# A change to a kernel

A Trainium2 kernel in raw Bass. Each change is traced through the code before it is run; then its result is given, and at the end why.

## The inputs

From the reference program:

~~~python
kernel_name = 'mk_seq_preln_d2_jaxref_r4_7ef2dd'
~~~

The reference program's inputs, by name, type and shape:

~~~text
L0_attn_x: float32 [16, 512, 256]
L0_attn_w_lhs: float32 [1, 1, 256]
L0_attn_w_rhs: float32 [1, 1, 256]
L0_ffn_kernel: bfloat16 [256, 256]
L0_ffn_input_scale: float32 [1]
L0_ffn_kernel_scale: float32 [1]
L0_ffn_bias: bfloat16 [256]
L1_attn_norm_w: float32 [256]
L1_attn_norm_b: float32 [256]
L1_attn_in_proj_w: float32 [1024, 256]
L1_attn_in_proj_b: float32 [1024]
L1_attn_conv_w: float32 [512, 1, 4]
L1_attn_conv_b: float32 [512]
L1_attn_x_proj_w: float32 [32, 512]
L1_attn_x_proj_b: float32 [32]
L1_attn_dt_proj_w: float32 [512, 512]
L1_attn_dt_proj_b: float32 [512]
L1_attn_A_log: float32 [512, 16]
L1_attn_D_param: float32 [512]
L1_attn_out_proj_w: float32 [256, 512]
L1_attn_out_proj_b: float32 [256]
L1_ffn_gate_w: float32 [8, 256]
L1_ffn_experts_gate_up: float32 [8, 704, 256]
L1_ffn_experts_down: float32 [8, 256, 352]
L1_ffn_shared_gate_w: float32 [704, 256]
L1_ffn_shared_up_w: float32 [704, 256]
L1_ffn_shared_down_w: float32 [256, 704]
L1_ffn_shared_expert_gate_w: float32 [1, 256]
~~~

## The kernel

This version passes the check below. Parts that the changes do not touch are left out, as marked.

~~~python
import concourse.bass as bass
from concourse import mybir
from contextlib import ExitStack
NB, T, D = 16, 512, 256
P = 128
TT = T // P
DC = D // P
DI = 512
MC = DI // P
NS = 16
TAPS = 4
E, I, SI = 8, 352, 704
NT = NB * TT
SLOTS_T = NT * 2 + E
# ... lines 15 to 19 left out
u32 = mybir.dt.uint32
# ... lines 21 to 23 left out
class Banks:
    def __init__(self, tensors, full):
        self.tensors, self.full = tensors, full
        self.fills, self.last = [0] * len(full), [None] * len(full)
        self.uses = {}
    def add(self, name, bank, *readers):
        self.uses[name] = (bank, self.fills[bank], self.last[bank], readers)
        self.fills[bank] += 1
        self.last[bank] = name
    def may_fill(self, eng, name, b, done, before):
        bank, _, last, _ = self.uses[name]
        if last:
            for sem, i in self.uses[last][3]:
                done(eng, sem, b, i)
        else:
            for sem, _ in self.uses[self.last[bank]][3]:
                before(eng, sem, b)
    def filled(self, eng, name, b):
        bank, fills = self.uses[name][:2]
        eng.wait_ge(self.full[bank], b * self.fills[bank] + 2 + fills)
    def fill_sem(self, name):
        return self.full[self.uses[name][0]]
    def __getitem__(self, name):
        return self.tensors[self.uses[name][0]]
# ... lines 48 to 53 stand in the diff
    top = ExitStack()
    with top:
        def psb(name, shape, dt=fp32):
            return top.enter_context(nc.sbuf_tensor(name, shape, dt))
        taken = []
        def sem(name):
            taken.append(nc.alloc_semaphore(name=name))
            return taken[-1]
        ident = psb("ident", [P, P])
        identb = psb("identb", [P, P], bf16)
        oh = psb("oh", [P, 2, NT, E])
        topw = psb("topw", [P, NT, 2])
        sharew = psb("sharew", [P, NT])
        banks = [top.enter_context(nc.psum_tensor(f"bank{k}", [P, 512], fp32)) for k in range(8)]
# ... lines 68 to 74 stand in the diff
        def sb(name, shape, dt=fp32):
            return ctx.enter_context(nc.sbuf_tensor(name, shape, dt))
        w_in = sb("w_in", [P, DC, 2 * DI])
        w_dt = sb("w_dt", [P, MC, DI])
        w_x = sb("w_x", [P, MC, 2 * NS])
        w_out = sb("w_out", [P, MC, D])
        w_gate = sb("w_gate", [P, DC, E + 1])
        kern = sb("kern", [P, DC, D], bf16)
        kq = sb("kq", [P, DC, D], bf16)
# ... lines 84 to 86 left out
        fbias = sb("fbias", [P, D], bf16)
# ... lines 88 to 95 left out
        half, eps = sb("half", [P, TT]), sb("eps", [P, TT])
# ... lines 97 to 142 left out
        sems = {}
# ... lines 144 to 150 left out
        def S(name):
            name = PLACE.get(name, (name,))[0]
            if name not in sems:
                sems[name] = sem(name)
            return sems[name]
# ... lines 156 to 172 left out
        def done(eng, name, b, i=None):
# ... lines 174 to 176 left out
            eng.wait_ge(S(name), b * (n * k) + k * (2 + i))
        def before(eng, name, b, i=0):
# ... lines 179 to 182 left out
            eng.wait_ge(S(name), b * (n * k) + k * (1 + i))
        front = Banks(banks[0:3], [sem(f"front_full{k}") for k in range(3)])
        late = Banks(banks[3:4], [sem("late_full")])
        scan = Banks(banks[4:6], [sem(f"scan_full{k}") for k in range(2)])
# ... lines 187 to 230 left out
        w_loaded, a_loaded, zero_ready, xs_zeroed = sem("w_loaded"), sem("a_loaded"), sem("zero_ready"), sem("xs_zeroed")
        waited = sem("waited")
        id_zero, id_ready, iota_ready = sem("id_zero"), sem("id_ready"), sem("iota_ready")
        consts, kq_chain, amat_ready = sem("consts"), sem("kq_chain"), sem("amat_ready")
# ... lines 235 to 243 left out
        def ap(t):
            return t if isinstance(t, bass.AP) else t[tuple(slice(None) for _ in t.shape)]
        def start_at_one(eng, names, bank_sems=()):
            for name in names:
                eng.sem_inc(S(name), UNIT.get(name, 1))
            for s in bank_sems:
                eng.sem_inc(s, 1)
        block = ctx.enter_context(nc.Block())
        @block.sync
        def _(sp_):
# ... lines 254 to 259 left out
            xs_v = xs_d.rearrange("(g p) d -> p g d", p=P)
            for g in range(0, SLOTS_T, 2):
                sp_.dma_start(xs_v[:, g:g + 2, :], zero[:, :].rearrange("p (g d) -> p g d", g=2)).then_inc(xs_zeroed, 16)
            x_v = a["x"].rearrange("b (j p) d -> p (b j) d", p=P)
            x3_v, x4_v = (d.rearrange("(g p) d -> p g d", p=P) for d in (x3_d, x4_d))
            def load(b):
                before(sp_, "base_ready", b)
                sp_.dma_start(x[:, :, :], x_v[:, bass.ds(b * TT, TT), :]).then_inc(S("x_loaded"), 16)
            def rows(b, states):
# ... lines 269 to 272 left out
            def store(b, par):
                done(sp_, "x3_ready", b)
                sp_.dma_start(x3_v[:, bass.ds(b * TT, TT), :], base3[:, par, :, :]).then_inc(S("x3_stored"), 16)
                done(sp_, "x4_ready", b)
                sp_.dma_start(x4_v[:, bass.ds(b * TT, TT), :], x4[:, :, :]).then_inc(S("x4_stored"), 16)
            def turn(b, par, with_late=True, with_front=True):
                if with_front:
                    load(b + 1)
                done(sp_, "b_stored", b)
                rows(b, range(0, NS // 2))
                if with_late:
                    store(b - 1, 1 - par)
                rows(b, range(NS // 2, NS))
# ... lines 286 to 292 left out
            sp_.wait_ge(S("x3_stored"), 16 * (NB + 1))
            sp_.wait_ge(S("x4_stored"), 16 * (NB + 1))
            sp_.wait_ge(xs_zeroed, 16 * (SLOTS_T // 2))
        @block.gpsimd
        def _(pool):
            g = nc.gpsimd
            g.memset(zero[:, :], 0.0).then_inc(zero_ready, 1)
            g.memset(half[:, :], -0.5).then_inc(zero_ready, 1)
            g.memset(eps[:, :], EPS).then_inc(zero_ready, 1)
            g.memset(ident[:, :], 0.0).then_inc(id_zero, 1)
# ... lines 303 to 310 left out
            def rstd_of(b, n, mvn):
                done(pool, f"mv{n}", b)
                g.tensor_tensor(ve[:, mvn, :], mv[:, mvn, :, 1], eps[:, :], ALU.add).then_inc(S(f"ve{n}"), 1)
# ... lines 314 to 364 left out
        def _(act):
# ... lines 366 to 369 left out
            def front_of(b, par):
# ... lines 371 to 389 left out
                for k in range(2):
                    front.filled(act, f"ffn{k}", b)
                    f(yb[:, 2 * k:2 * k + 2, :], front[f"ffn{k}"][:, :].rearrange("p (j d) -> p j d", j=2), ACT.Copy,
                      scale=s_both[:, 0:1]).then_inc(S("yb_ready"), 1)
                yield AT["r4T"]
                for c in range(DC):
                    front.filled(act, f"r4T{c}", b)
                    f(r4T[:, c, :], front[f"r4T{c}"][:, :], ACT.Identity, bias=nb_[:, c:c + 1],
                      scale=nw[:, c:c + 1]).then_inc(S("r4T_ready"), 1)
# ... lines 399 to 447 left out
        def _(dve):
# ... lines 449 to 578 left out
            def late_of(b, par):
                for m in range(MC):
# ... lines 581 to 587 left out
                    v.tensor_tensor(zs[:, par, m, :], y2[:, m % 2, :], zs[:, par, m, :], ALU.mult).then_inc(S("y3_ready"), 1)
                for k in range(2):
# ... lines 590 to 594 left out
                    v.tensor_tensor(x3, late[f"out{k}"][:, :].rearrange("p (j d) -> p j d", j=2), x3, ALU.add).then_inc(S("x3_ready"), 1)
# ... lines 596 to 603 left out
                v.tensor_copy(lg[:, :, :], late["logit"][:, 0:TT * (E + 1)].rearrange("p (t e) -> p t e", e=E + 1)).then_inc(S("lg_ready"), 1)
                done(dve, "lg_ready", b)
                v.tensor_reduce(lmax[:, :], lg[:, :, 0:E], AX.X, ALU.max).then_inc(S("lmax_ready"), 1)
# ... lines 607 to 611 left out
                v.tensor_reduce(lsum[:, :], lexp[:, :, :], AX.X, ALU.add).then_inc(S("lsum_ready"), 1)
# ... lines 613 to 619 left out
                dve.sem_inc(waited, 1)
# ... lines 621 to 624 left out
                dve.sem_inc(waited, 1)
# ... lines 626 to 640 left out
                v.tensor_scalar(sg1[:, :], sg[:, :], 1.0, None, ALU.add).then_inc(S("sg1_ready"), 1)
# ... lines 642 to 644 left out
                v.tensor_copy(sharew[:, bass.ds(b * TT, TT)], sg2[:, :]).then_inc(S("routed"), 1)
            def scans(b, par, streams):
                def add_state(s, t):
                    scan.filled(dve, f"hT{s}.{t}", b)
                    hT, c = scan[f"hT{s}.{t}"], cT[:, par, t, s:s + 1]
                    if s == 0:
                        v.tensor_scalar(acc[:, t, :], hT[:, :], c, None, ALU.mult).then_inc(S("acc_ready"), 1)
                    else:
                        done(dve, "acc_ready", b, (s - 1) * TT + t)
                        v.scalar_tensor_tensor(acc[:, t, :], hT[:, :], c, acc[:, t, :], ALU.mult, ALU.add).then_inc(S("acc_ready"), 1)
# ... lines 655 to 671 left out
        def _(pe):
            mm, tr = nc.tensor.matmul, nc.tensor.transpose
# ... lines 674 to 797 left out
            def scans(b, par, streams):
                def transpose_state(s, t):
                    if t == 0:
                        done(pe, "scan_done", b, s * MC + MC - 1)
                    scan.may_fill(pe, f"hT{s}.{t}", b, done, before)
                    for m in range(MC):
                        last = tr(scan[f"hT{s}.{t}"][:, m * P:(m + 1) * P], h[:, s % 2, m, t * P:(t + 1) * P], ident[:, :])
                    last.then_inc(scan.fill_sem(f"hT{s}.{t}"), 1)
# ... lines 806 to 808 left out
                        for t in ((0, 1), (2,), (3,), ())[m]:
                            transpose_state(s - 1, t)
                    issue(streams, n)
                for t in range(TT):
# ... lines 813 to 819 stand in the diff
            return ctx.enter_context(nc.sbuf_tensor(name, shape, dt))
        def sems(name):
            return [sem(f"{name}{k}") for k in range(2)]
        IC = [(0, 128), (128, 128), (256, 96)]
        SC = [(c * P, min(P, SI - c * P)) for c in range((SI + P - 1) // P)]
        ND = 4
        w_gu = sb("w_gu", [P, E, DC, 2 * I])
        w_dn = sb("w_dn", [P, E, len(IC), D])
        w_su = sb("w_su", [P, DC, 2 * SI])
        w_sd = sb("w_sd", [P, len(SC), D])
        tri = sb("tri", [P, P])
        ones = sb("ones", [P, NT])
# ... lines 832 to 841 left out
        pos = sb("pos", [P, 2, NT], u32)
        tstart = sb("tstart", [1, SLOTS_T])
        eid, eidi = sb("eid", [1, SLOTS_T]), sb("eidi", [1, SLOTS_T], i32)
        idx = sb("idx", [P, ND, 2], u32)
        xrow = sb("xrow", [P, ND, D])
        w_loaded, w_sloaded = sem("ew_loaded"), sem("sw_loaded")
        waited = sem("waited_")
        tri_made, ones_made, tst_made, both_made = sem("tri_made"), sem("ones_made"), sem("tst_made"), sem("both_made")
        counted, chain, pos_ready = sem("counted"), sem("pos_chain"), sem("pos_ready")
        row_in = [sem(f"row_in{k}") for k in range(ND)]
        idx_copied = [sem(f"idx_copied{k}") for k in range(ND)]
        row_free = [sem(f"row_free{k}") for k in range(ND)]
        dispatched = [sem(f"dispatched{k}") for k in range(ND)]
        xe, xeT = sb("xe", [P, 2, D]), sb("xeT", [P, 2, DC, P])
        gt, gg, hh = sb("gt", [P, 2, I]), sb("gg", [P, 2, I]), sb("hh", [P, 2, I])
        hT = sb("hT", [P, 2, len(IC), P])
        ye = sb("ye", [P, 2, D])
# ... lines 859 to 894 stand in the diff
            def _(pool):
                g = nc.gpsimd
                g.memset(tri[:, :], 1.0).then_inc(ones_made, 1)
                g.memset(ones[:, :], 1.0).then_inc(ones_made, 1)
                g.memset(ones_p[:, :], 1.0).then_inc(ones_made, 1)
                pool.wait_ge(ones_made, 3)
                g.affine_select(out=tri[:, :], in_=tri[:, :], compare_op=ALU.is_gt, fill=0.0, base=0,
                                pattern=[[1, P]], channel_multiplier=-1).then_inc(tri_made, 1)
                g.iota(tstart[:, :], pattern=[[P, SLOTS_T]], base=0, channel_multiplier=0,
                       allow_small_or_imprecise_dtypes=True).then_inc(tst_made, 1)
                pool.wait_ge(pos_ready, 1)
                with pool.Fori(0, NT // ND) as t:
                    for k in range(ND):
                        pool.wait_ge(row_in[k], t * 16 + 16)
                        for w in range(2):
                            last = g.tensor_copy(idx[:, k, w:w + 1], pos[:, w, bass.ds(t * ND + k, 1)])
                        last.then_inc(idx_copied[k], 1)
                        pool.wait_ge(idx_copied[k], t + 1)
                        pool.sem_inc(waited, 1)
                        for w in range(2):
                            g.indirect_dma_start(xs_d, bass.IndirectOffsetOnAxis(idx[:, k, w:w + 1], 0), xrow[:, k, :], None)\
                                .then_inc(dispatched[k], 16)
                    for k in range(ND):
                        pool.wait_ge(dispatched[k], t * 32 + 32)
                        pool.sem_inc(row_free[k], 1)
            @block.tensor
            def _(pe):
                pe.wait_ge(both_made, 1)
                pe.wait_ge(tri_made, 1)
# ... lines 924 to 929 stand in the diff
                n = [0]
                def link(ins):
                    n[0] += 1
                    ins.then_inc(chain, 1)
                    dve.wait_ge(chain, n[0])
                v.tensor_tensor(both[:, :, :], oh[:, 0, :, :], oh[:, 1, :, :], ALU.add).then_inc(both_made, 1)
                dve.wait_ge(counted, 2)
                dve.wait_ge(ones_made, 3)
                link(v.tensor_copy(cnt[:, :, :], banks[1][:, :].rearrange("p (t e) -> p t e", e=E)))
                for e in range(E):
                    last = v.tensor_tensor_scan(run[:, :, e], ones[:, :], cnt[:, :, e], 0.0, ALU.mult, ALU.add)
                link(last)
                link(v.tensor_scalar(padf[:, :], run[:, NT - 1, :], float(P - 1), None, ALU.add))
                link(v.tensor_copy(padi[:, :], padf[:, :]))
                link(v.tensor_scalar(padi[:, :], padi[:, :], -P, None, ALU.bitwise_and))
                link(v.tensor_copy(padded[:, :], padi[:, :]))
                link(v.tensor_tensor_scan(ends[:, :], ones[:, 0:E], padded[:, :], 0.0, ALU.mult, ALU.add))
                link(v.tensor_tensor(offs[:, :], ends[:, :], padded[:, :], ALU.subtract))
                link(v.tensor_tensor(slot[:, :, :], run[:, :, :], cnt[:, :, :], ALU.subtract))
                link(v.tensor_tensor(slot[:, :, :], slot[:, :, :], banks[0][:, :].rearrange("p (t e) -> p t e", e=E), ALU.add))
                link(v.tensor_tensor(slot[:, :, :], slot[:, :, :], offs[:, :].unsqueeze(1).broadcast_to([P, NT, E]), ALU.add))
                for w in range(2):
                    link(v.tensor_tensor(prod[:, :, :], slot[:, :, :], oh[:, w, :, :], ALU.mult))
                    link(v.tensor_reduce(posf[:, w, :], prod[:, :, :], AX.X, ALU.add))
                v.tensor_copy(pos[:, :, :], posf[:, :, :]).then_inc(pos_ready, 1)
                dve.wait_ge(tst_made, 1)
                link(v.tensor_scalar(eid[:, :], tstart[:, :], ends[0:1, 0:1], None, ALU.is_ge))
# ... lines 957 to 964 stand in the diff
                for k in range(2):
                    for s in freeing:
                        sp_.sem_inc(s[k], 1)
                    sp_.sem_inc(ye_out[k], 16)
                with sp_.Fori(0, SLOTS_T // 2) as t:
# ... lines 970 to 1023 stand in the diff
            def _(dve):
                v = nc.vector
                with dve.Fori(0, SLOTS_T // 2) as t:
                    for k in range(2):
                        dve.wait_ge(gt_ready[k], t + 2)
                        v.scalar_tensor_tensor(gg[:, k, :], gt[:, k, :], 1.0, banks[2 * k][:, 0:I], ALU.add, ALU.mult)\
                            .then_inc(gg_ready[k], 1)
                        dve.wait_ge(gg_ready[k], t + 2)
# ... lines 1032 to 1148 stand in the diff
           L1_attn_norm_w, L1_attn_norm_b, L1_attn_in_proj_w, L1_attn_in_proj_b, L1_attn_conv_w, L1_attn_conv_b,
           L1_attn_x_proj_w, L1_attn_x_proj_b, L1_attn_dt_proj_w, L1_attn_dt_proj_b, L1_attn_A_log, L1_attn_D_param,
           L1_attn_out_proj_w, L1_attn_out_proj_b, L1_ffn_gate_w, L1_ffn_experts_gate_up, L1_ffn_experts_down,
           L1_ffn_shared_gate_w, L1_ffn_shared_up_w, L1_ffn_shared_down_w, L1_ffn_shared_expert_gate_w):
# ... lines 1153 to 1157 left out
    def column(vec):
        return np.asarray(vec).reshape(-1, P).T
    given = dict(
# ... lines 1161 to 1168 left out
        s_g=t(L1_ffn_shared_gate_w), s_u=t(L1_ffn_shared_up_w), s_dn=t(L1_ffn_shared_down_w))
# ... lines 1170 to 1179 left out
~~~

## The check

Each version is built for the chip and then run in the instruction-level simulator with its race detector on. The run must end, and the outputs must be finite and agree with the reference within bounds. A version can fail by a data race, a semaphore race, a deadlock, NaN or inf, wrong values, a read of memory that it has not written, or a refusal by the build. The simulator fills memory that was never written with NaN and refuses most reads of bytes that still belong to an earlier tile. The race detector takes semaphore waits and drains, with what follows from them, as order. Queue order serves between TensorE's matmuls and transposes, except in the row-tile case below; on another engine it does not order a compute instruction's write after an earlier compute instruction's read, whatever the distance. It also counts as data races, when nothing orders them, two engines on one PSUM bank and 32-partition quadrant, reads included; two matmuls from different row tiles of one tiling mode into one bank and quadrant; and two Pool instructions in which different Q7 cores both read or both write the same 16 partitions, the cores being counted from each operand's start partition. A wait on an engine's compute instruction covers its earlier compute instructions. Most reads of SBUF or PSUM bytes last written under another tensor's name are refused, padding included.

## Change 1, to the kernel above

~~~diff
--- before.py
+++ after.py
@@ -48,6 +48,7 @@
 def build(nc, a, out):
     x3_d = nc.dram_tensor("x3_scratch", (NB * T, D), fp32, kind="Internal").ap()
     x4_d = nc.dram_tensor("x4_scratch", (NB * T, D), fp32, kind="Internal").ap()
+    base_d = nc.dram_tensor("base_scratch", (NB * T, D), fp32, kind="Internal").ap()
     bd = nc.dram_tensor("b_scratch", (NB * NS, T), fp32, kind="Internal").ap()
     xs_d = nc.dram_tensor("slots_in", (SLOTS_T * P, D), fp32, kind="Internal").ap()
     ys_d = nc.dram_tensor("slots_out", (SLOTS_T * P, D), fp32, kind="Internal").ap()
@@ -68,7 +69,7 @@
         layers(nc, sem, a, ident, identb, oh, topw, sharew, banks, x3_d, x4_d, bd, xs_d)
         nc.clear_and_free_semaphores(taken)
         nc.all_engine_barrier()
-        experts(nc, sem, a, out, ident, oh, topw, sharew, banks, x3_d, x4_d, xs_d, ys_d)
+        experts(nc, sem, a, out, ident, oh, topw, sharew, banks, x3_d, x4_d, base_d, xs_d, ys_d)
 def layers(nc, sem, a, ident, identb, oh, topw, sharew, banks, x3_d, x4_d, bd, xs_d):
     ctx = ExitStack()
     with ctx:
@@ -813,7 +814,7 @@
                     transpose_state(NS - 1, t)
                 issue(streams, END - 1)
             turns(pe, scans, front_of, late_of)
-def experts(nc, sem, a, out, ident, oh, topw, sharew, banks, x3_d, x4_d, xs_d, ys_d):
+def experts(nc, sem, a, out, ident, oh, topw, sharew, banks, x3_d, x4_d, base_d, xs_d, ys_d):
     ctx = ExitStack()
     with ctx:
         def sb(name, shape, dt=fp32):
@@ -859,36 +860,58 @@
         xe_in, xe_T, xeT_ready = sems("xe_in"), sems("xe_T"), sems("xeT_ready")
         g_full, u_full, gt_ready, gg_ready, hh_ready = sems("g_full"), sems("u_full"), sems("gt_ready"), sems("gg_ready"), sems("hh_ready")
         h_T, hT_ready, y_full, ye_ready, ye_out = sems("h_T"), sems("hT_ready"), sems("y_full"), sems("ye_ready"), sems("ye_out")
-        xs, x3s, xsT = sb("xs", [P, 2, D]), sb("x3s", [P, 2, D]), sb("xsT", [P, 2, DC, P])
-        sht, shg = sb("sht", [P, 2, len(SC), P]), sb("shg", [P, 2, len(SC), P])
-        shh = sb("shh", [P, 2, len(SC), P])
-        ids = sb("ids", [P, 2, 2], u32)
-        y1s, y2s = sb("y1s", [P, 2, D]), sb("y2s", [P, 2, D])
-        s1, s2, s3, fin = sb("s1", [P, 2, D]), sb("s2", [P, 2, D]), sb("s3", [P, 2, D]), sb("fin", [P, 2, D])
-        rows_in, ids_ready, y1_in, y2_in = sems("rows_in"), sems("ids_ready"), sems("y1_in"), sems("y2_in")
-        xs_T, xsT_ready = sems("xs_T"), sems("xsT_ready")
-        sg_full, sht_ready, shg_ready, su_full, shh_ready, sd_full = (sem(n) for n in (
-            "sg_full", "sht_ready", "shg_ready", "su_full", "shh_ready", "sd_full"))
-        s1_ready, s2_ready, s3_ready, fin_ready, stored = (sems(n) for n in (
-            "s1_ready", "s2_ready", "s3_ready", "fin_ready", "stored"))
+        xs, x3s, xsT = sb("xs", [P, 2, D]), sb("x3s", [P, 2, 2, D]), sb("xsT", [P, 2, 2, DC, P])
+        sht, shg = sb("sht", [P, len(SC), 2, P]), sb("shg", [P, len(SC), 2, P])
+        shh = sb("shh", [P, 2, len(SC), 2, P])
+        sbase = sb("sbase", [P, 2, D])
+        xs_in, x3s_in = sems("xs_in"), sems("x3s_in")
+        xs_T, xsT_ready, sg_full, sht_ready, shg_ready, su_full, shh_ready, sd_full, sbase_ready, sbase_out = (sem(n) for n in (
+            "xs_T", "xsT_ready", "sg_full", "sht_ready", "shg_ready", "su_full", "shh_ready", "sd_full", "sbase_ready", "sbase_out"))
+        ids = sb("ids", [P, ND, 2], u32)
+        bse, y1s, y2s, s1, fin = (sb(n, [P, ND, D]) for n in ("bse", "y1s", "y2s", "s1", "fin"))
+        ids_ready, base_in, y1_in, y2_in, s1_ready, fin_ready, stored = (
+            [sem(f"{n}{k}") for k in range(ND)] for n in ("ids_ready", "base_in", "y1_in", "y2_in", "s1_ready", "fin_ready", "stored"))
+        PAIRS = NT // 2
+        x3_v, x4_v, base_v = (d.rearrange("(g p) d -> p g d", p=P) for d in (x3_d, x4_d, base_d))
+        def pair_turns(eng, first, turn, last):
+            first()
+            with eng.Fori(0, PAIRS // 2 - 1) as t:
+                turn(t * 2 + 1, 1, t)
+                turn(t * 2 + 2, 0, t + 1)
+            last()
+        PIECES = [(j, 0, P, 2) for j in range(len(SC) // 2 - 1)] + [(len(SC) // 2 - 1, 0, P, 1), (len(SC) // 2 - 1, 1, SC[-1][1], 1)]
+        def piece(buf, j, at, rows, n):
+            return buf[0:rows, 2 * j + at:2 * j + at + n, :, :].rearrange("p n k t -> p (n k t)")
+        def in_bank(bank, at, rows, n):
+            return bank[0:rows, at * 2 * P:(at + n) * 2 * P]
         with nc.Block() as block:
             @block.sync
             def _(sp_):
+                for half, name in enumerate(("s_g", "s_u")):
+                    sp_.dma_start(w_su[:, :, half * SI:(half + 1) * SI], a[name].rearrange("(c p) n -> p c n", p=P)).then_inc(w_sloaded, 16)
+                for k, (at, size) in enumerate(SC):
+                    sp_.dma_start(w_sd[0:size, k, :], a["s_dn"][at:at + size, :]).then_inc(w_sloaded, 16)
                 gu_v = a["e_gu"].rearrange("e (c p) n -> e p c n", p=P)
                 for e in range(E):
                     sp_.dma_start(w_gu[:, e, :, :], gu_v[e, :, :, :]).then_inc(w_loaded, 16)
                     for k, (at, size) in enumerate(IC):
                         sp_.dma_start(w_dn[0:size, e, k, :], a["e_dn"][e, at:at + size, :]).then_inc(w_loaded, 16)
-                for half, name in enumerate(("s_g", "s_u")):
-                    sp_.dma_start(w_su[:, :, half * SI:(half + 1) * SI], a[name].rearrange("(c p) n -> p c n", p=P)).then_inc(w_sloaded, 16)
-                for k, (at, size) in enumerate(SC):
-                    sp_.dma_start(w_sd[0:size, k, :], a["s_dn"][at:at + size, :]).then_inc(w_sloaded, 16)
                 for k in range(ND):
                     sp_.sem_inc(row_free[k], 1)
+                for s in (xs_T, xsT_ready, shg_ready, shh_ready):
+                    sp_.sem_inc(s, 1)
+                sp_.sem_inc(sbase_ready, 2)
+                sp_.sem_inc(sbase_out, 16)
                 with sp_.Fori(0, NT // ND) as t:
-                    for k in range(ND):
-                        sp_.wait_ge(row_free[k], t + 1)
-                        sp_.dma_start(xrow[:, k, :], x4_d[bass.ds((t * ND + k) * P, P), :]).then_inc(row_in[k], 16)
+                    for q in range(2):
+                        for k in (2 * q, 2 * q + 1):
+                            sp_.wait_ge(row_free[k], t + 1)
+                            sp_.dma_start(xrow[:, k, :], x4_d[bass.ds((t * ND + k) * P, P), :]).then_inc(row_in[k], 16)
+                        p = t * 2 + q
+                        sp_.wait_ge(xs_T, p + 1)
+                        sp_.dma_start(xs[:, :, :], x4_v[:, bass.ds(p * 2, 2), :]).then_inc(xs_in[q], 16)
+                        sp_.wait_ge(sbase_ready, p + 1)
+                        sp_.dma_start(x3s[:, q, :, :], x3_v[:, bass.ds(p * 2, 2), :]).then_inc(x3s_in[q], 16)
                 sp_.wait_ge(w_loaded, 16 * E * (1 + len(IC)))
                 sp_.wait_ge(w_sloaded, 16 * (2 + len(SC)))
             @block.gpsimd
@@ -924,6 +947,77 @@
                 bf = both[:, :, :].rearrange("p t e -> p (t e)")
                 nc.tensor.matmul(banks[0][:, :], tri[:, :], bf, start=True, stop=True).then_inc(counted, 1)
                 nc.tensor.matmul(banks[1][:, :], ones_p[:, :], bf, start=True, stop=True).then_inc(counted, 1)
+                mm, tr = nc.tensor.matmul, nc.tensor.transpose
+                pe.wait_ge(w_sloaded, 16 * (2 + len(SC)))
+                pe.wait_ge(pos_ready, 1)
+                def rows_in(p, par, i):
+                    pe.wait_ge(xs_in[par], i * 16 + 16)
+                    pe.wait_ge(xsT_ready, p + 1)
+                    for k in range(2):
+                        for c in range(DC):
+                            last = tr(banks[6][:, (k * DC + c) * P:(k * DC + c + 1) * P], xs[:, k, c * P:(c + 1) * P], ident[:, :])
+                    last.then_inc(xs_T, 1)
+                def gate_up(p, par):
+                    pe.wait_ge(xsT_ready, p + 2)
+                    for half, full, read in ((0, sg_full, shg_ready), (1, su_full, shh_ready)):
+                        pe.wait_ge(read, p + 1)
+                        for n, (at, size) in enumerate(SC):
+                            for c in range(DC):
+                                last = mm(banks[half * 3 + n // 2][0:size, (n % 2) * 2 * P:(n % 2 + 1) * 2 * P],
+                                          w_su[:, c, half * SI + at:half * SI + at + size],
+                                          xsT[:, par, :, c, :], start=c == 0, stop=c == DC - 1)
+                            if n % 2:
+                                last.then_inc(full, 1)
+                def down(p, par):
+                    pe.wait_ge(shh_ready, p + 2)
+                    pe.wait_ge(sbase_ready, p + 2)
+                    for k in range(2):
+                        for n, (at, size) in enumerate(SC):
+                            last = mm(banks[7][:, k * D:(k + 1) * D], shh[0:size, par, n, k, :], w_sd[0:size, n, :],
+                                      start=n == 0, stop=n == len(SC) - 1)
+                    last.then_inc(sd_full, 1)
+                def first():
+                    rows_in(0, 0, 0)
+                    gate_up(0, 0)
+                    rows_in(1, 1, 0)
+                def turn(p, par, i):
+                    gate_up(p, par)
+                    rows_in(p + 1, 1 - par, i + par)
+                    down(p - 1, 1 - par)
+                def last_():
+                    gate_up(PAIRS - 1, 1)
+                    down(PAIRS - 2, 0)
+                    down(PAIRS - 1, 1)
+                pair_turns(pe, first, turn, last_)
+            @block.scalar
+            def _(act):
+                f = nc.scalar.activation
+                def gate(p):
+                    for j, at, rows, n in PIECES:
+                        act.wait_ge(sg_full, p * 3 + j + 1)
+                        last = f(piece(sht, j, at, rows, n), in_bank(banks[j], at, rows, n), ACT.Tanh, scale=0.5)
+                        if at or n == 2:
+                            last.then_inc(sht_ready, 1)
+                def rows_in(p, par):
+                    act.wait_ge(xs_T, p + 2)
+                    f(xsT[:, par, :, :, :], banks[6][:, :].rearrange("p (k c t) -> p k c t", k=2, c=DC), ACT.Copy).then_inc(xsT_ready, 1)
+                def store(p):
+                    act.wait_ge(sbase_ready, p + 3)
+                    act.dma_start(base_v[:, bass.ds(p * 2, 2), :], sbase[:, :, :]).then_inc(sbase_out, 16)
+                def first():
+                    rows_in(0, 0)
+                    gate(0)
+                    rows_in(1, 1)
+                def turn(p, par, i):
+                    gate(p)
+                    rows_in(p + 1, 1 - par)
+                    store(p - 1)
+                def last_():
+                    gate(PAIRS - 1)
+                    store(PAIRS - 2)
+                    store(PAIRS - 1)
+                pair_turns(act, first, turn, last_)
+                act.wait_ge(sbase_out, 16 * (PAIRS + 1))
             @block.vector
             def _(dve):
                 v = nc.vector
@@ -957,8 +1051,38 @@
                 for e in range(1, E - 1):
                     link(v.scalar_tensor_tensor(eid[:, :], tstart[:, :], ends[0:1, e:e + 1], eid[:, :], ALU.is_ge, ALU.add))
                 link(v.tensor_copy(eidi[:, :], eid[:, :]))
+                def hidden(p, par):
+                    dve.wait_ge(shh_ready, p + 1)
+                    for j, at, rows, n in PIECES:
+                        dve.wait_ge(sht_ready, p * 3 + j + 1)
+                        last = v.scalar_tensor_tensor(piece(shg, j, at, rows, n), piece(sht, j, at, rows, n), 1.0,
+                                                      in_bank(banks[j], at, rows, n), ALU.add, ALU.mult)
+                    last.then_inc(shg_ready, 1)
+                    dve.wait_ge(shg_ready, p + 2)
+                    for j, at, rows, n in PIECES:
+                        dve.wait_ge(su_full, p * 3 + j + 1)
+                        last = v.scalar_tensor_tensor(piece(shh[:, par], j, at, rows, n), piece(shg, j, at, rows, n), 0.5,
+                                                      in_bank(banks[3 + j], at, rows, n), ALU.mult, ALU.mult)
+                    last.then_inc(shh_ready, 1)
+                def base(p, par, i):
+                    dve.wait_ge(sd_full, p + 1)
+                    dve.wait_ge(x3s_in[par], i * 16 + 16)
+                    dve.wait_ge(sbase_out, p * 16 + 16)
+                    for k in range(2):
+                        last = v.scalar_tensor_tensor(sbase[:, k, :], banks[7][:, k * D:(k + 1) * D], sharew[:, bass.ds(p * 2 + k, 1)],
+                                                      x3s[:, par, k, :], ALU.mult, ALU.add)
+                    last.then_inc(sbase_ready, 1)
+                def first():
+                    hidden(0, 0)
+                def turn(p, par, i):
+                    hidden(p, par)
+                    base(p - 1, 1 - par, i if par else i - 1)
+                def last_():
+                    hidden(PAIRS - 1, 1)
+                    base(PAIRS - 2, 0, PAIRS // 2 - 1)
+                    base(PAIRS - 1, 1, PAIRS // 2 - 1)
+                pair_turns(dve, first, turn, last_)
         freeing = (xeT_ready, gg_ready, hh_ready, hT_ready, ye_ready, xe_T, h_T, y_full, gt_ready)
-        xs_v, ys_v = (d.rearrange("(g p) d -> g p d", p=P) for d in (xs_d, ys_d))
         with nc.Block() as block:
             @block.sync
             def _(sp_):
@@ -970,54 +1094,99 @@
                     for k in range(2):
                         sp_.wait_ge(xe_T[k], t + 1)
                         sp_.dma_start(xe[:, k, :], xs_d[bass.ds((t * 2 + k) * P, P), :]).then_inc(xe_in[k], 16)
+            def expert_turns(eng, first, turn, last):
+                first()
+                with eng.Fori(0, SLOTS_T // 2 - 1) as t:
+                    turn(here=(1, t), after=(0, t + 1), behind=(0, t))
+                    turn(here=(0, t + 1), after=(1, t + 1), behind=(1, t))
+                last()
+            LAST = SLOTS_T // 2 - 1
             @block.tensor
             def _(pe):
                 mm, tr = nc.tensor.matmul, nc.tensor.transpose
-                with pe.Fori(0, SLOTS_T // 2) as t:
-                    for k in range(2):
-                        e = pe.value_load(eidi[0:1, bass.ds(t * 2 + k, 1)], min_val=0, max_val=E - 1)
-                        pe.wait_ge(xe_in[k], t * 16 + 16)
-                        pe.wait_ge(ye_ready[k], t + 1)
+                def expert_of(k, i):
+                    return pe.value_load(eidi[0:1, bass.ds(i * 2 + k, 1)], min_val=0, max_val=E - 1)
+                def rows_in(k, i):
+                    pe.wait_ge(xe_in[k], i * 16 + 16)
+                    pe.wait_ge(ye_ready[k], i + 1)
+                    for c in range(DC):
+                        last = tr(banks[4 + k][:, c * P:(c + 1) * P], xe[:, k, c * P:(c + 1) * P], ident[:, :])
+                    last.then_inc(xe_T[k], 1)
+                def gate_up(k, i):
+                    e = expert_of(k, i)
+                    pe.wait_ge(xeT_ready[k], i + 2)
+                    pe.wait_ge(hh_ready[k], i + 1)
+                    for half, full in ((0, g_full), (1, u_full)):
                         for c in range(DC):
-                            last = tr(banks[4 + k][:, c * P:(c + 1) * P], xe[:, k, c * P:(c + 1) * P], ident[:, :])
-                        last.then_inc(xe_T[k], 1)
-                        pe.wait_ge(xeT_ready[k], t + 2)
-                        pe.wait_ge(hh_ready[k], t + 1)
-                        for half, full in ((0, g_full), (1, u_full)):
-                            for c in range(DC):
-                                last = mm(banks[2 * k + half][:, 0:I], xeT[:, k, c, :],
-                                          w_gu[:, bass.ds(e, 1), c, half * I:(half + 1) * I].rearrange("p a n -> p (a n)"),
-                                          start=c == 0, stop=c == DC - 1)
-                            last.then_inc(full[k], 1)
-                        pe.wait_ge(hh_ready[k], t + 2)
-                        pe.wait_ge(hT_ready[k], t + 1)
-                        for n, (at, size) in enumerate(IC):
-                            last = tr(banks[6 + k][0:size, n * P:(n + 1) * P], hh[:, k, at:at + size], ident[:, :])
-                        last.then_inc(h_T[k], 1)
-                        pe.wait_ge(hT_ready[k], t + 2)
-                        for n, (at, size) in enumerate(IC):
-                            last = mm(banks[4 + k][:, 0:D], hT[0:size, k, n, :],
-                                      w_dn[0:size, bass.ds(e, 1), n, :].rearrange("p a n -> p (a n)"),
-                                      start=n == 0, stop=n == len(IC) - 1)
-                        last.then_inc(y_full[k], 1)
+                            last = mm(banks[2 * k + half][:, 0:I], xeT[:, k, c, :],
+                                      w_gu[:, bass.ds(e, 1), c, half * I:(half + 1) * I].rearrange("p a n -> p (a n)"),
+                                      start=c == 0, stop=c == DC - 1)
+                        last.then_inc(full[k], 1)
+                def hidden(k, i):
+                    pe.wait_ge(hh_ready[k], i + 2)
+                    pe.wait_ge(hT_ready[k], i + 1)
+                    for n, (at, size) in enumerate(IC):
+                        last = tr(banks[6 + k][0:size, n * P:(n + 1) * P], hh[:, k, at:at + size], ident[:, :])
+                    last.then_inc(h_T[k], 1)
+                def down(k, i):
+                    e = expert_of(k, i)
+                    pe.wait_ge(hT_ready[k], i + 2)
+                    for n, (at, size) in enumerate(IC):
+                        last = mm(banks[4 + k][:, 0:D], hT[0:size, k, n, :],
+                                  w_dn[0:size, bass.ds(e, 1), n, :].rearrange("p a n -> p (a n)"),
+                                  start=n == 0, stop=n == len(IC) - 1)
+                    last.then_inc(y_full[k], 1)
+                def first():
+                    rows_in(0, 0)
+                    gate_up(0, 0)
+                    rows_in(1, 0)
+                def turn(here, after, behind):
+                    gate_up(*here)
+                    hidden(*behind)
+                    down(*behind)
+                    rows_in(*after)
+                def last():
+                    gate_up(1, LAST)
+                    hidden(0, LAST)
+                    down(0, LAST)
+                    hidden(1, LAST)
+                    down(1, LAST)
+                expert_turns(pe, first, turn, last)
             @block.scalar
             def _(act):
                 f = nc.scalar.activation
-                with act.Fori(0, SLOTS_T // 2) as t:
-                    for k in range(2):
-                        act.wait_ge(xe_T[k], t + 2)
-                        f(xeT[:, k, :, :], banks[4 + k][:, 0:D].rearrange("p (c n) -> p c n", c=DC), ACT.Copy)\
-                            .then_inc(xeT_ready[k], 1)
-                        act.wait_ge(g_full[k], t + 1)
-                        f(gt[:, k, :], banks[2 * k][:, 0:I], ACT.Tanh, scale=0.5).then_inc(gt_ready[k], 1)
-                        act.wait_ge(h_T[k], t + 2)
-                        f(hT[:, k, 0:2, :], banks[6 + k][:, 0:2 * P].rearrange("p (c n) -> p c n", c=2), ACT.Copy)
-                        f(hT[0:IC[2][1], k, 2, :], banks[6 + k][0:IC[2][1], 2 * P:3 * P], ACT.Copy).then_inc(hT_ready[k], 1)
-                        act.wait_ge(y_full[k], t + 2)
-                        act.wait_ge(ye_out[k], t * 16 + 16)
-                        f(ye[:, k, :], banks[4 + k][:, 0:D], ACT.Copy).then_inc(ye_ready[k], 1)
-                        act.wait_ge(ye_ready[k], t + 2)
-                        act.dma_start(ys_d[bass.ds((t * 2 + k) * P, P), :], ye[:, k, :]).then_inc(ye_out[k], 16)
+                def rows_in(k, i):
+                    act.wait_ge(xe_T[k], i + 2)
+                    f(xeT[:, k, :, :], banks[4 + k][:, 0:D].rearrange("p (c n) -> p c n", c=DC), ACT.Copy).then_inc(xeT_ready[k], 1)
+                def gate(k, i):
+                    act.wait_ge(g_full[k], i + 1)
+                    f(gt[:, k, :], banks[2 * k][:, 0:I], ACT.Tanh, scale=0.5).then_inc(gt_ready[k], 1)
+                def hidden(k, i):
+                    act.wait_ge(h_T[k], i + 2)
+                    f(hT[:, k, 0:2, :], banks[6 + k][:, 0:2 * P].rearrange("p (c n) -> p c n", c=2), ACT.Copy)
+                    f(hT[0:IC[2][1], k, 2, :], banks[6 + k][0:IC[2][1], 2 * P:3 * P], ACT.Copy).then_inc(hT_ready[k], 1)
+                def result(k, i):
+                    act.wait_ge(y_full[k], i + 2)
+                    act.wait_ge(ye_out[k], i * 16 + 16)
+                    f(ye[:, k, :], banks[4 + k][:, 0:D], ACT.Copy).then_inc(ye_ready[k], 1)
+                    act.wait_ge(ye_ready[k], i + 2)
+                    act.dma_start(ys_d[bass.ds((i * 2 + k) * P, P), :], ye[:, k, :]).then_inc(ye_out[k], 16)
+                def first():
+                    rows_in(0, 0)
+                    gate(0, 0)
+                    rows_in(1, 0)
+                def turn(here, after, behind):
+                    hidden(*behind)
+                    gate(*here)
+                    result(*behind)
+                    rows_in(*after)
+                def last():
+                    hidden(0, LAST)
+                    gate(1, LAST)
+                    result(0, LAST)
+                    hidden(1, LAST)
+                    result(1, LAST)
+                expert_turns(act, first, turn, last)
                 for k in range(2):
                     act.wait_ge(ye_out[k], 16 + 16 * (SLOTS_T // 2))
             @block.vector
@@ -1032,117 +1201,54 @@
                         dve.wait_ge(u_full[k], t + 1)
                         v.scalar_tensor_tensor(hh[:, k, :], gg[:, k, :], 0.5, banks[2 * k + 1][:, 0:I], ALU.mult, ALU.mult)\
                             .then_inc(hh_ready[k], 1)
-        shared_freeing = (xs_T, xsT_ready, s1_ready, s2_ready, s3_ready, fin_ready, ids_ready)
         flat = out.rearrange("b t d -> (b t) d")
         with nc.Block() as block:
             @block.sync
             def _(sp_):
-                for k in range(2):
-                    for s in shared_freeing:
+                for k in range(ND):
+                    for s in (s1_ready, fin_ready, ids_ready):
                         sp_.sem_inc(s[k], 1)
                     sp_.sem_inc(stored[k], 16)
-                for s in (sht_ready, shg_ready, shh_ready):
-                    sp_.sem_inc(s, 1)
-                with sp_.Fori(0, NT // 2) as t:
-                    for k in range(2):
-                        sp_.wait_ge(xs_T[k], t + 1)
-                        sp_.wait_ge(fin_ready[k], t + 1)
-                        sp_.dma_start(xs[:, k, :], x4_d[bass.ds((t * 2 + k) * P, P), :]).then_inc(rows_in[k], 16)
-                        sp_.dma_start(x3s[:, k, :], x3_d[bass.ds((t * 2 + k) * P, P), :]).then_inc(rows_in[k], 16)
+                with sp_.Fori(0, NT // ND) as t:
+                    for k in range(ND):
+                        sp_.wait_ge(s1_ready[k], t + 1)
+                        sp_.dma_start(bse[:, k, :], base_d[bass.ds((t * ND + k) * P, P), :]).then_inc(base_in[k], 16)
             @block.gpsimd
             def _(pool):
                 g = nc.gpsimd
-                with pool.Fori(0, NT // 2) as t:
-                    for k in range(2):
-                        pool.wait_ge(s3_ready[k], t + 1)
+                with pool.Fori(0, NT // ND) as t:
+                    for k in range(ND):
+                        pool.wait_ge(fin_ready[k], t + 1)
                         for w in range(2):
-                            last = g.tensor_copy(ids[:, k, w:w + 1], pos[:, w, bass.ds(t * 2 + k, 1)])
+                            last = g.tensor_copy(ids[:, k, w:w + 1], pos[:, w, bass.ds(t * ND + k, 1)])
                         last.then_inc(ids_ready[k], 1)
                         pool.wait_ge(ids_ready[k], t + 2)
                         pool.sem_inc(waited, 1)
                         for w, (ys, s) in enumerate(((y1s, y1_in), (y2s, y2_in))):
                             g.indirect_dma_start(ys[:, k, :], None, ys_d, bass.IndirectOffsetOnAxis(ids[:, k, w:w + 1], 0))\
                                 .then_inc(s[k], 16)
-            @block.tensor
-            def _(pe):
-                mm, tr = nc.tensor.matmul, nc.tensor.transpose
-                with pe.Fori(0, NT // 2) as t:
-                    for k in range(2):
-                        pe.wait_ge(rows_in[k], t * 32 + 32)
-                        pe.wait_ge(s3_ready[k], t + 1)
-                        for c in range(DC):
-                            last = tr(banks[6 + k][:, c * P:(c + 1) * P], xs[:, k, c * P:(c + 1) * P], ident[:, :])
-                        last.then_inc(xs_T[k], 1)
-                    for k in range(2):
-                        pe.wait_ge(xsT_ready[k], t + 2)
-                    for half, full in ((0, sg_full), (1, su_full)):
-                        for n, (at, size) in enumerate(SC):
-                            if n % 2 == 0:
-                                pe.wait_ge(shh_ready, t + 1)
-                            for c in range(DC):
-                                last = mm(banks[half * 3 + n // 2][0:size, (n % 2) * 2 * P:(n % 2 + 1) * 2 * P],
-                                          w_su[:, c, half * SI + at:half * SI + at + size],
-                                          xsT[:, :, c, :], start=c == 0, stop=c == DC - 1)
-                        last.then_inc(full, 1)
-                    pe.wait_ge(shh_ready, t + 2)
-                    for k in range(2):
-                        for n, (at, size) in enumerate(SC):
-                            last = mm(banks[6 + k][:, 0:D], shh[0:size, k, n, :], w_sd[0:size, n, :],
-                                      start=n == 0, stop=n == len(SC) - 1)
-                    last.then_inc(sd_full, 1)
-            def chunk(buf, n):
-                return buf[0:SC[n][1], :, n, :]
-            @block.scalar
-            def _(act):
-                f = nc.scalar.activation
-                with act.Fori(0, NT // 2) as t:
-                    for k in range(2):
-                        act.wait_ge(xs_T[k], t + 2)
-                        f(xsT[:, k, :, :], banks[6 + k][:, 0:D].rearrange("p (c n) -> p c n", c=DC), ACT.Copy)\
-                            .then_inc(xsT_ready[k], 1)
-                    act.wait_ge(sg_full, t + 1)
-                    for n, (at, size) in enumerate(SC):
-                        last = f(chunk(sht, n), banks[n // 2][0:size, (n % 2) * 2 * P:(n % 2 + 1) * 2 * P].rearrange("p (k n) -> p k n", k=2),
-                                 ACT.Tanh, scale=0.5)
-                    last.then_inc(sht_ready, 1)
-                    for k in range(2):
-                        act.wait_ge(fin_ready[k], t + 2)
-                        act.dma_start(flat[bass.ds((t * 2 + k) * P, P), :], fin[:, k, :]).then_inc(stored[k], 16)
-                for k in range(2):
-                    act.wait_ge(stored[k], 16 + 16 * (NT // 2))
             @block.vector
             def _(dve):
                 v = nc.vector
-                with dve.Fori(0, NT // 2) as t:
-                    dve.wait_ge(sht_ready, t + 2)
-                    for n, (at, size) in enumerate(SC):
-                        last = v.scalar_tensor_tensor(chunk(shg, n), chunk(sht, n), 1.0,
-                                                      banks[n // 2][0:size, (n % 2) * 2 * P:(n % 2 + 1) * 2 * P].rearrange("p (k n) -> p k n", k=2),
-                                                      ALU.add, ALU.mult)
-                    last.then_inc(shg_ready, 1)
-                    dve.wait_ge(shg_ready, t + 2)
-                    dve.wait_ge(su_full, t + 1)
-                    for n, (at, size) in enumerate(SC):
-                        last = v.scalar_tensor_tensor(chunk(shh, n), chunk(shg, n), 0.5,
-                                                      banks[3 + n // 2][0:size, (n % 2) * 2 * P:(n % 2 + 1) * 2 * P].rearrange("p (k n) -> p k n", k=2),
-                                                      ALU.mult, ALU.mult)
-                    last.then_inc(shh_ready, 1)
-                    for k in range(2):
+                with dve.Fori(0, NT // ND) as t:
+                    for k in range(ND):
+                        dve.wait_ge(base_in[k], t * 16 + 16)
                         dve.wait_ge(y1_in[k], t * 16 + 16)
-                        dve.wait_ge(rows_in[k], t * 32 + 32)
-                        v.scalar_tensor_tensor(s1[:, k, :], y1s[:, k, :], wcol(topw, t * 2 + k, 0), x3s[:, k, :], ALU.mult, ALU.add)\
+                        v.scalar_tensor_tensor(s1[:, k, :], y1s[:, k, :], wcol(topw, t * ND + k, 0), bse[:, k, :], ALU.mult, ALU.add)\
                             .then_inc(s1_ready[k], 1)
                         dve.wait_ge(s1_ready[k], t + 2)
                         dve.wait_ge(y2_in[k], t * 16 + 16)
-                        v.scalar_tensor_tensor(s2[:, k, :], y2s[:, k, :], wcol(topw, t * 2 + k, 1), s1[:, k, :], ALU.mult, ALU.add)\
-                            .then_inc(s2_ready[k], 1)
-                    dve.wait_ge(sd_full, t + 1)
-                    for k in range(2):
-                        v.tensor_scalar(s3[:, k, :], banks[6 + k][:, 0:D], sharew[:, bass.ds(t * 2 + k, 1)], None, ALU.mult)\
-                            .then_inc(s3_ready[k], 1)
-                        dve.wait_ge(s3_ready[k], t + 2)
                         dve.wait_ge(stored[k], t * 16 + 16)
-                        v.tensor_tensor(fin[:, k, :], s3[:, k, :], s2[:, k, :], ALU.add).then_inc(fin_ready[k], 1)
+                        v.scalar_tensor_tensor(fin[:, k, :], y2s[:, k, :], wcol(topw, t * ND + k, 1), s1[:, k, :], ALU.mult, ALU.add)\
+                            .then_inc(fin_ready[k], 1)
+            @block.scalar
+            def _(act):
+                with act.Fori(0, NT // ND) as t:
+                    for k in range(ND):
+                        act.wait_ge(fin_ready[k], t + 2)
+                        act.dma_start(flat[bass.ds((t * ND + k) * P, P), :], fin[:, k, :]).then_inc(stored[k], 16)
+                for k in range(ND):
+                    act.wait_ge(stored[k], 16 + 16 * (NT // ND))
 def wcol(topw, i, w):
     return topw[:, bass.ds(i, 1), w:w + 1].rearrange("p a b -> p (a b)")
 def kernel(L0_attn_x, L0_attn_w_lhs, L0_attn_w_rhs, L0_ffn_kernel, L0_ffn_input_scale, L0_ffn_kernel_scale, L0_ffn_bias,
~~~

### Trace

1. Hunks in order.
- `build` adds DRAM `base_d` and passes it to `experts`.
- The buffers change: `x3s [P,2,2,D]`, `xsT [P,2,2,DC,P]`, chunk-major `sht`/`shg`, double `shh`, `sbase`, and ND-deep `ids`, `bse`, `y1s`, `y2s`, `s1`, `fin`. New semaphores and the helpers `pair_turns`, `piece` and `in_bank` come with them.
- Block 1 gains the shared expert: sync loads, PE on banks 0-7, ACT, DVE.
- `xs_v, ys_v` go. Block 2 turns PE and ACT into a skewed pipeline.
- Block 3 loses PE and the shared work, and combines `bse` with two gathered rows.

2. Constants. NT=64, PAIRS=32, SLOTS_T=136, SI=704, so SC has 6 chunks, the last of 64 rows. PIECES = (0,0,128,2), (1,0,128,2), (2,0,128,1), (2,1,64,1). `pair_turns` runs p=0, then t=0..14 gives p=1..30, then p=31. The ten-name and seven-name unpackings match their lists.

3. Loads. `xs_T` starts at 1, so sync sends p=0 at once, and p=1 needs 2, which is after `rows_in(0)` transposed. Single `xs` is therefore not overwritten while read. PE waits `xs_in[par] >= i*16+16`. In turn p=1, `rows_in(2,0,0+1)` asks for 32 on `xs_in[0]`, the second load there. In turn p=2, `rows_in(3,1,1+0)` asks for 32 on `xs_in[1]`. In turn p=30, i=15 asks for 256 on `xs_in[1]`, its 16th load. For `x3s`, `sbase_ready` starts at 2. Load p=2 needs 3, so `base(0)` has read that half.

4. Could sync stall against PE? At p=2 it issues `xs` once `xs_T >= 3` (after `rows_in(1)` in `first`), then holds on `sbase_ready >= 3`. That needs `base(0)`, hence `down(0)`, which PE issues after `rows_in(2)`; its load was already sent. ACT's `gate(1)` and `rows_in(2)` precede `store(0)`, so nothing it owes PE sits behind the store. The Pool loop at t=0 needs rows 0..3, sent before p=1's `xs`. Every leg moves.

5. Gate and up banks. PE increments `sg_full` at n=1,3,5: three per pair. ACT's `p*3+j+1` waits for the whole of bank j. `sht_ready` rises on pieces 0, 1 and 3, so both j=2 pieces on DVE wait for p*3+3, after ACT has left bank 2. ACT and DVE thus do not share a bank. For p+1, PE waits `shg_ready >= p+2`, after DVE finished banks 0-2 and `sht`, so ACT's overwrite of `sht` follows too. The up half waits `shh_ready >= p+2`, after banks 3-5 were read. Counting used banks 0 and 1; PE's `pos_ready` wait puts the DVE reads first.

6. Does DVE order its own buffers? `shg` is rewritten only after `shh_ready >= p+1`, the preceding pair's last read. The second loop waits `shg_ready >= p+2`. `shh[par]` was read by `down(p-2)`; PE issued it before `gate_up(p)`, whose `su_full` DVE awaits. The TensorE page of the Trainium skill says matmuls start and complete in program order, so that wait covers the read.

7. Bank 6 takes four 128-column transposes, 512 fp32, one bank. `rows_in(p)` waits `xsT_ready >= p+1`, ACT's copy of p-1; ACT waits `xs_T >= p+2`. `xsT[par]` is rewritten after PE's `rows_in(p)`, which follows `gate_up(p-1)` and so `gate_up(p-2)`. The moving operand `xsT[:, par, :, c, :]` is 128x256, in (k,t) column order, matching `shh[...,n,k,:]`.

8. Bank 7. Does the second `start` spoil the first half? The k=0 group is complete before k=1 starts; as the PSUM page of the Trainium skill has it, bits are cleared, not data. `down(p)` waits `sbase_ready >= p+2`: p=0 has 2, p=1 needs `base(0)` to have left the bank. `base` indices: p=0 uses i=0, p=1 uses 1-1=0, p=30 and 31 use 15. `sbase` waits for 16+16p stored; `store(p)` waits p+3. ACT ends on 16*33=528, so `base_d` is whole before block 3.

9. Unwritten bytes? Chunk 5 is computed, read and loaded only on 64 rows; `w_sd` likewise. The two-chunk pieces cover full 128-row chunks. Operands start at partition 0, GpSimd has no PSUM, and DVE takes one PSUM input. `w_sloaded` totals 8 DMAs and PE waits 128.

10. Initial increments: could a semaphore wait be met by rival increments? PE's first step needs `xs_in`, a DMA sync issues after all its initial increments. DVE's first `shg_ready` needs that work as well, so engine counts only follow sync's.

11. Space: weights 87,040 bytes; new set 2048+4096+4096+6144+6144+12288+2048+20480 = 57,344; other printed buffers are about 25 KiB plus small hidden ones. This stays well below 208 KiB. Semaphores come to roughly a hundred.

12. Block 2. Order: rows(0,0), gate_up(0,0), rows(1,0); then gate_up(1,0), hidden(0,0), down(0,0), rows(0,1); t runs 0..66 and `last` takes slot 67. `down(k,i)` writes bank 4+k after `xeT` was copied; `rows_in(k,i+1)` waits `ye_ready[k] >= i+2`. `gate_up(k,i+1)` waits `hh_ready[k] >= i+2`, protecting banks 2k, 2k+1, `gt` and `gg`. `hh[k]` is rewritten after `u_full` of i+1, which PE issues after `hidden(k,i)`; `hT[k]` after `hidden(k,i+1)`, following `down(k,i)`. ACT hidden(0,0) needs `hh`, fed by gate(0,0) in `first`; gate(1,0) then follows, and DVE's k=1 turn gets it. No cycle. `down` reloads its expert from the same (k,i), so indices agree.

13. Block 3. `bse[k]` reload waits `s1_ready >= t+1`; gathers and `ids` wait `fin_ready >= t+1`, after both gathers were consumed. `s1[k]` rewriting waits `y1_in`, issued after the earlier `fin`. `fin` waits `stored`. The last wait is 16+256. The sum is x3 + share*shared + two weighted rows, as before. `ds(t*ND+k,1)` reaches 63.

14. The riskiest new access is DVE's `shh[:, par]` write against PE's earlier `down`, closed by `dve.wait_ge(su_full, p * 3 + j + 1)`. What remains is the builder's handling of more `value_load` registers and partial indexing, which the printed lines do not contradict. The forecast is a pass.

Verdict before the run: it passes the check (chance of passing: 83 in 100).

### Result

The version passed the check.

## Why change 1 passed

A near version deadlocked:

~~~text
DeadlockException: Deadlock detected!
simulate(): machine quiescent with 6 timeline(s) still parked — deadlock:
  Core 0: SP waits for DVE, DVE waits for PE, PE waits for SP.
  The program has branches, so an instruction said to be still to come may never run.
  Core 0: SP is stuck at I-9183 (DMACopy, kernel.py:914): sbase_ready (Sem162) is 2 and must be >= 3. DVE I-9796 (TensorScalarPtr, kernel.py:1072) would add 1, but comes 5 instructions after I-10915, where DVE is stuck; 3 more instructions would add to it.
[cut]
~~~

From that version to this one:

~~~diff
--- before.py
+++ after.py
@@ -865,5 +865,5 @@
         shh = sb("shh", [P, 2, len(SC), 2, P])
         sbase = sb("sbase", [P, 2, D])
-        xs_in = sems("xs_in")
+        xs_in, x3s_in = sems("xs_in"), sems("x3s_in")
         xs_T, xsT_ready, sg_full, sht_ready, shg_ready, su_full, shh_ready, sd_full, sbase_ready, sbase_out = (sem(n) for n in (
             "xs_T", "xsT_ready", "sg_full", "sht_ready", "shg_ready", "su_full", "shh_ready", "sd_full", "sbase_ready", "sbase_out"))
@@ -912,5 +912,5 @@
                         sp_.dma_start(xs[:, :, :], x4_v[:, bass.ds(p * 2, 2), :]).then_inc(xs_in[q], 16)
                         sp_.wait_ge(sbase_ready, p + 1)
-                        sp_.dma_start(x3s[:, q, :, :], x3_v[:, bass.ds(p * 2, 2), :]).then_inc(xs_in[q], 16)
+                        sp_.dma_start(x3s[:, q, :, :], x3_v[:, bass.ds(p * 2, 2), :]).then_inc(x3s_in[q], 16)
                 sp_.wait_ge(w_loaded, 16 * E * (1 + len(IC)))
                 sp_.wait_ge(w_sloaded, 16 * (2 + len(SC)))
@@ -952,5 +952,5 @@
                 pe.wait_ge(pos_ready, 1)
                 def rows_in(p, par, i):
-                    pe.wait_ge(xs_in[par], i * 32 + 32)
+                    pe.wait_ge(xs_in[par], i * 16 + 16)
                     pe.wait_ge(xsT_ready, p + 1)
                     for k in range(2):
@@ -1067,5 +1067,5 @@
                 def base(p, par, i):
                     dve.wait_ge(sd_full, p + 1)
-                    dve.wait_ge(xs_in[par], i * 32 + 32)
+                    dve.wait_ge(x3s_in[par], i * 16 + 16)
                     dve.wait_ge(sbase_out, p * 16 + 16)
                     for k in range(2):
~~~

The easiest place to break is sync's pair loop. It sends `xs` for pair p, then holds on `sp_.wait_ge(sbase_ready, p + 1)` before `x3s`. At p=2 that wait needs 3. `sbase_ready` starts at 2, and its next increment comes from DVE's `base(0, ...)`, which waits for `down(0, ...)`. PE issues that after `rows_in(2, ...)`.

PE must therefore pass `rows_in(2, ...)` on the `xs` load alone. Here it does: `xs` has its own semaphore, and `pe.wait_ge(xs_in[par], i * 16 + 16)` asks for 32 at i=1, the second `xs` load on `xs_in[0]`, already issued.

In the near version `x3s` also incremented `xs_in[q]`, and PE asked for `i * 32 + 32`, 64 at i=1. Pair 0 gave 32 and pair 2's `xs` 16, so 48 was the most it could reach without pair 2's `x3s`. The message shows that cycle: SP at I-9183, `sbase_ready` "is 2 and must be >= 3"; SP waits for DVE, DVE for PE, PE for SP. DVE's stop at I-10915 is likely its `sd_full` wait; the excerpt does not name it.

The deciding rule, from the code, is that a wait must not count a load that is held until after the waiter's own later work.

On a chip. No chip run of this version is shown, and a pass in the simulator leaves that open.

The trace in hindsight. The forecast was right. Step 4 decided it: sync holds on `sbase_ready >= 3`, but "its load was already sent", so PE reaches `down(0)`. Step 3's count of 32 on `xs_in[0]` supports it.

Step 11 is false in "other printed buffers are about 25 KiB": those printed, from `ident` to `ye` with `idx`, come to 30,336 bytes, about 29.6 KiB. The conclusion on space stands.

Step 11's "small hidden ones" rested on left-out lines and step 14's builder remark on a guess; the pass settles both doubts, space and the extra `value_load` registers. Step 14 named `shh` as the riskiest access, while the near run broke at the place closed in step 4.

To carry over. When a loader's loop gates a second load on a consumer's progress, and the consumer is skewed by a pair, check that the wait for the first load does not also count the second.
